# A change to a kernel

A Trainium2 kernel in raw Bass. Each change is traced through the code before it is run; then its result is given, and at the end why.

## The inputs

From the reference program:

~~~python
kernel_name = 'mk_prb_d2_jaxref_r8_2739e7'
~~~

The reference program's inputs, by name, type and shape:

~~~text
L0_attn_hidden_states: float32 [4, 512, 256]
L0_attn_w_qkv: float32 [768, 256]
L0_attn_b_qkv: float32 [768]
L0_attn_w_out: float32 [256, 256]
L0_attn_b_out: float32 [256]
L0_ffn_gate_weight: float32 [16, 256]
L0_ffn_w_gate: float32 [16, 256, 176]
L0_ffn_w_up: float32 [16, 256, 176]
L0_ffn_w_down: float32 [16, 176, 256]
L0_ffn_ws_gate: float32 [256, 352]
L0_ffn_ws_up: float32 [256, 352]
L0_ffn_ws_down: float32 [352, 256]
L1_attn_w_qkv: float32 [384, 256]
L1_attn_b_qkv: float32 [384]
L1_attn_w_out: float32 [256, 256]
L1_attn_b_out: float32 [256]
L1_ffn_W1: float32 [7, 256, 256]
L1_ffn_Wg: float32 [7, 256, 256]
L1_ffn_W2: float32 [7, 256, 256]
L1_ffn_Ws1: float32 [256, 256]
L1_ffn_Wsg: float32 [256, 256]
L1_ffn_Ws2: float32 [256, 256]
L1_ffn_gate_w: float32 [256, 7]
L1_ffn_gate_b: float32 [7]
L1_ffn_biases: float32 [7]
~~~

## The kernel

This version passes the check below. Parts that the changes do not touch are left out, as marked.

~~~python
import concourse.bass as bass
from concourse import mybir
from contextlib import ExitStack
P = 128
B, S, H = 4, 512, 256
T = B * S
TT = T // P
KH = H // P
QT = S // P
E0, TOP0, F0, FS0 = 16, 4, 176, 352
E1, TOP1, F1 = 7, 3, 256
NE, TOP, F = (E0, E1), (TOP0, TOP1), (F0, F1)
# ... lines 13 to 16 left out
WD = 2 * KH * P + H
# ... lines 18 to 20 left out
WE1 = KH * 2 * WD
NCH1 = (E1 + 1) * KH
NFS0, NFS1 = 3, F1 // P
NG, R, HD = 8, 4, 8
# ... lines 25 to 39 stand in the diff
    with ctx:
        i32, u32 = mybir.dt.int32, mybir.dt.uint32
        def place(name, col, shape, dt=f32):
            return nc.alloc_sbuf_tensor_at(name, shape, dt, offset=SBUF0 + 4 * col)
        def sem(name):
            return ctx.enter_context(nc.semaphore(name))
        SM, M = 4096, 6688
        x = place("x", 0, [P, TT, H])
        const = place("const", SM, [P, CF])
        bias = place("bias", SM + 832, [P, BF])
        st = place("st", SM + 1368, [P, TT, 6])
        mv = place("mv", SM + 1464, [P, TT, 2])
        zero = place("zero", SM + 1496, [P, 2])
# ... lines 53 to 55 left out
        slot = [place(f"slot{l}", SM + 2144 + 64 * l, [P, TT * TOP[l]], i32) for l in range(2)]
# ... lines 57 to 61 left out
        xt0, xn0, aw0, work0 = M + 2960, M + 11152, M + 15280, M + 19440
        stg0, buf0 = M + 34816, M + 38464
        xn1, xt1, aw1, on1 = M + 20528, M + 24656, M + 34912, M + 40576
        rt1 = on1 + 2048
# ... lines 66 to 73 stand in the diff
            e, k = NE[l], TOP[l]
            shapes = {"r8": [TT, 8], "m8": [TT, 8], "i8": [TT, 8], "fi": [TT, k], "oh": [TT, k, e], "mask": [TT, e],
                      "tmp": [TT, k, e], "scan0": [25, e], "scan1": [25, e], "base": [TT, e], "cmpb": [2 * NPAIR[l] * e]}
            return {n: place(f"{n}_{l}", cols[n], [P] + s, u32 if n == "i8" else f32) for n, s in shapes.items()}
# ... lines 78 to 96 left out
        hb = [place(f"hb{l}", a + 3592, [P, 2, F1]) for l, (a, c) in enumerate(two)]
        hbh = [place(f"hbh{l}", c, [P, 2, 2 * KH, P], f32r) for l, (a, c) in enumerate(two)]
        hbl = [place(f"hbl{l}", c + 1024, [P, 2, 2 * KH, P], f32r) for l, (a, c) in enumerate(two)]
        yb = [place(f"yb{l}", c + 2048, [P, 2, 2, H]) for l, (a, c) in enumerate(two)]
        yg = [place(f"yg{l}", M, [P, B, TOP[l], QT, H]) for l in range(2)]
        shared = (work0 + 4608, M + 12288)
        hs_hi = [place(f"hs_hi{l}", c, [P, 4, S], f32r) for l, c in enumerate(shared)]
        hs_lo = [place(f"hs_lo{l}", c + 2048, [P, 4, S], f32r) for l, c in enumerate(shared)]
        sgs = [place(f"sgs{l}", c + 4096, [P, 2, S]) for l, c in enumerate(shared)]
# ... lines 106 to 114 stand in the diff
        fills = const[:, CF0 + 2 * P + 96:CF0 + 2 * P + 96 + NJ]
        token = const[:, CF - 5 - TT:CF - 5]
        choice = const[:, CF - 5:CF - 1]
        upper = const[:, CF - 1:CF]
        bq0, bq1 = bias[:, 0:6], bias[:, 6:9]
        gate_b, route_b = bias[:, 9:9 + E1], bias[:, 9 + E1:9 + 2 * E1]
        bo = [bias[:, BF - (2 - i) * H:BF - (1 - i) * H] for i in range(2)]
        def carve(tensor):
            at = [0]
            def take(*shape):
                n = 1
                for s in shape:
                    n *= s
                ap = tensor[:, at[0]:at[0] + n]
                at[0] += n
                if len(shape) == 2:
                    ap = ap.rearrange("p (a b) -> p a b", b=shape[1])
                if len(shape) == 3:
                    ap = ap.rearrange("p (a b c) -> p a b c", b=shape[1], c=shape[2])
                return ap
            return take
        def attention_weights(l, aw, nq, ng):
            take = carve(awr[l])
            a = [take(aw), take(aw)]
            q0, o0 = KH * ng, KH * ng + KH * nq
            return [(w[:, q0:o0].rearrange("p (k n) -> p k n", k=KH),
# ... lines 141 to 149 stand in the diff
        v_hi, v_lo = tr(QT, H), tr(QT, H)
        p_hi, p_lo = tr(QT, S), tr(QT, S)
        c_hi, c_lo = tr(KH, S), tr(KH, S)
        vt = tf(KH, S)
        prob = tf(QT, S)
        sm = tf(4, QT)
        work_r1, work_f1 = place("work_r1", M, [P, 13824], f32r), place("work_f1", M + 13824, [P, 6704])
        tr, tf = carve(work_r1), carve(work_f1)
        qc_hi, qc_lo = tr(KH, S), tr(KH, S)
        kc_hi, kc_lo = tr(S), tr(S)
        qs = [tr(S) for _ in range(2)]
        qm = [tr(S) for _ in range(2)]
        km = [tr(R, S) for _ in range(4)]
        mz = tr(QT, R, 32)
        kv = tf(S)
        va = tf(QT, NG, 32)
        pt = [tf(R, S) for _ in range(2)]
# ... lines 167 to 173 stand in the diff
        s_raw, s_split, s_wh = sem("s_raw"), sem("s_split"), sem("s_wh")
        s_dve, s_xb, s_ve, s_rt = sem("s_dve"), sem("s_xb"), sem("s_ve"), sem("s_rt")
        s_xn, s_xnT, s_xh, s_xl = sem("s_xn"), sem("s_xnT"), sem("s_xh"), sem("s_xl")
        s_lg, s_ex, s_exd, s_lc = sem("s_lg"), sem("s_ex"), sem("s_exd"), sem("s_lc")
        a_pj, a_hi, a_lo, a_vt, a_vx = sem("a_pj"), sem("a_hi"), sem("a_lo"), sem("a_vt"), sem("a_vx")
        a_vh, a_vl, a_sc, a_m, a_n = sem("a_vh"), sem("a_vl"), sem("a_sc"), sem("a_m"), sem("a_n")
        a_e, a_r, a_p, a_pt, a_ph, a_pl = (sem(n) for n in ("a_e", "a_r", "a_p", "a_pt", "a_ph", "a_pl"))
        a_cx, a_ch, a_cl, a_o, a_y = (sem(n) for n in ("a_cx", "a_ch", "a_cl", "a_o", "a_y"))
        f_gu, f_s, f_h, f_hi, f_lo, f_dn, f_y = (sem(n) for n in ("f_gu", "f_s", "f_h", "f_hi", "f_lo", "f_dn", "f_y"))
        s_out = sem("s_out")
        m_mask, m_pre, m_tot, m_slot = (sem(n) for n in ("m_mask", "m_pre", "m_tot", "m_slot"))
        m_init, m_dc, m_scat = sem("m_init"), sem("m_dc"), sem("m_scat")
        m_ws, m_wsh, m_wsl = sem("m_ws"), sem("m_wsh"), sem("m_wsl")
        w_raw, w_hi, w_pool = [sem(f"w_raw{i}") for i in range(3)], sem("w_hi"), sem("w_pool")
        m_raw, m_whi, m_wlo, m_ps = [sem(f"m_raw{i}") for i in range(4)], sem("m_whi"), sem("m_wlo"), sem("m_ps")
        m_xb, m_st = ([sem(f"{n}{i}") for i in range(2)] for n in ("m_xb", "m_st"))
        m_ix, m_tx, m_xh, m_xl = (sem(n) for n in ("m_ix", "m_tx", "m_xh", "m_xl"))
        m_u, m_sg, m_h, m_pad = sem("m_u"), sem("m_sg"), sem("m_h"), sem("m_pad")
        m_th, m_hh, m_hl, m_d, m_y = (sem(n) for n in ("m_th", "m_hh", "m_hl", "m_d", "m_y"))
        m_yg, m_fin = [sem(f"m_yg{b}") for b in range(B)], sem("m_fin")
# ... lines 194 to 203 left out
        def scattered(l, n):
            return n + l * 16 * TT * TOP0
        def choices(l, n):
            return 2 * (n + l * TOP0)
# ... lines 208 to 214 stand in the diff
        b_nh, b_nl, b_o, b_y = (sem(n) for n in ("b_nh", "b_nl", "b_o", "b_y"))
        xg = [nc.dram_tensor(f"xg{l}", (ROWS[l], HX), f32, kind="Internal").ap() for l in range(2)]
        yk = [nc.dram_tensor(f"yk{l}", (TOP[l] * T + PAD, H), f32, kind="Internal").ap() for l in range(2)]
        block = ctx.enter_context(nc.Block())
        SPLIT_A0, SPLIT_A1 = 1, 3
        def expert0(e):
            return wexp[0][:, e * WE0:(e + 1) * WE0]
        def xt_bank(layer, b, k):
            return 2 * k + b if layer == 1 and b < 2 else 2 * b + k
# ... lines 224 to 236 stand in the diff
                sp.dma_start(x[:, b * QT:(b + 1) * QT, :],
                             x_in[b * S:(b + 1) * S, :].rearrange("(p t) h -> p t h", t=QT)).then_inc(s_x[b], 16)
            sp.dma_start(const[:], const_in).then_inc(s_c, 16)
            sp.dma_start(bias[:], bias_in).then_inc(s_c, 16)
            sp.dma_start(raw0[:], aw0_in).then_inc(s_raw, 16)
            sp.dma_start(ws_raw[:], ws0_in.rearrange("(f p) c -> p f c", p=P)).then_inc(m_ws, 16)
            sp.wait_ge(s_split, SPLIT_A0)
            for l in range(2):
                n = ROWS[l] // PAD
                sp.dma_start(xg[l].rearrange("(n p) h -> n p h", p=PAD),
                             pad_in[l * PAD:(l + 1) * PAD, :].unsqueeze(0).broadcast_to([n, PAD, HX])).then_inc(m_init, 16)
            def load_expert(e):
                if e >= 3:
                    sp.wait_ge(w_pool, e - 2)
                sp.dma_start(stage0[:, e % 3, :], moe0_in[e * P:(e + 1) * P, :]).then_inc(w_raw[e % 3], 16)
            def load_pair(l, j):
                if j >= 2:
                    sp.wait_ge(m_tx, pairs(l, j - 1))
                    sp.wait_ge(m_ix, pairs(l, j - 1))
                sp.dma_start(xb[l][:, j % 2], xg[l][j * 2 * P:(j + 1) * 2 * P, :].rearrange("(n p) h -> p n h", p=P)
                             ).then_inc(m_xb[j % 2], 16)
            def load_results(l, b, k):
                r = k * T + b * S
                sp.dma_start(yg[l][:, b, k], yk[l][r:r + S, :].rearrange("(p t) h -> p t h", t=QT)).then_inc(m_yg[b], 16)
            for e in range(4):
                load_expert(e)
            sp.wait_ge(m_scat, scattered(0, 16 * TT * TOP0))
# ... lines 264 to 268 left out
            for j in range(2, NPAIR[0]):
# ... lines 270 to 272 left out
                if j == 12:
                    sp.wait_ge(w_pool, E0)
                    sp.dma_start(raw1[0][:], aw1_in[:, 0:AWA]).then_inc(s_raw, 16)
                    sp.dma_start(raw1[1][:], aw1_in[:, AWA:AW1]).then_inc(s_raw, 16)
            for i in range(2):
                sp.wait_ge(m_st[i], pairs_by_two(0, 32, NPAIR[0] // 2))
# ... lines 279 to 290 stand in the diff
            for n in range(4):
                load_weights(n)
            sp.wait_ge(m_scat, scattered(1, 16 * TT * TOP1))
            sp.wait_ge(b_nt, 2 * B)
# ... lines 295 to 303 left out
            for i in range(2):
                sp.wait_ge(m_st[i], pairs_by_two(1, 32, len(range(i, NPAIR[1], 2))))
# ... lines 306 to 308 left out
            for b in range(B):
                sp.wait_ge(f_y, batches(1, b + 1))
                sp.wait_ge(m_fin, b + 1)
                sp.dma_start(out[b * S:(b + 1) * S, :].rearrange("(p t) h -> p t h", t=QT),
                             x[:, b * QT:(b + 1) * QT, :]).then_inc(s_out, 16)
            sp.wait_ge(s_out, 16 * B)
        @block.gpsimd
        def _(pool):
            nc.gpsimd.memset(zero[:, 0:1], 0.0).then_inc(s_zero, 1)
            nc.gpsimd.memset(zero[:, 1:2], -0.5).then_inc(s_zero, 1)
# ... lines 319 to 321 left out
            def root(layer, b):
                pool.wait_ge(s_ve, layer * B + b + 1)
                nc.gpsimd.tensor_tensor(rs[:, 2, b * QT:(b + 1) * QT], rs[:, 0, b * QT:(b + 1) * QT],
                                        zero[:, 1:2].broadcast_to([P, QT]), ALU.pow).then_inc(s_rt, 1)
            for b in range(B):
                root(0, b)
            def add_bias(layer):
                pool.wait_ge(s_xn, (layer + 1) * TT)
                nc.gpsimd.tensor_tensor(x[:], x[:], bo[layer].unsqueeze(1).broadcast_to([P, TT, H]),
                                        ALU.add).then_inc(s_xb, 1)
            def dispatch(l, n):
# ... lines 333 to 337 left out
                if t == 0:
# ... lines 339 to 342 left out
                    nc.gpsimd.tensor_tensor(column(0), token, choice[:, k:k + 1].broadcast_to([P, TT]), ALU.add).then_inc(m_dc, 1)
                    high(column(1), wk[l][:].rearrange("p (t k) -> p t k", k=TOP[l])[:, :, k]).then_inc(m_dc, 1)
                    pool.wait_ge(m_dc, choices(l, k + 1))
                at = t * TOP[l] + k
# ... lines 347 to 361 left out
            def add_results(l, b):
                pool.wait_ge(m_yg[b], 16 * (TOP[l] + l * TOP0))
                for k in (0, 2) if l == 0 else (1,):
                    nc.gpsimd.tensor_tensor(yg[l][:, b, k], yg[l][:, b, k], yg[l][:, b, k + 1], ALU.add).then_inc(m_ps, 1)
# ... lines 366 to 377 left out
            for j in range(NPAIR[0]):
# ... lines 379 to 381 left out
                if j == 16:
                    for i, c in enumerate((slice(0, AWA), slice(AWA, AW1))):
                        pool.wait_ge(s_wh, 2 + i)
                        nc.gpsimd.tensor_tensor(awr[1][:, AW1 + c.start:AW1 + c.stop], raw1[i][:],
                                                awr[1][:, c].bitcast(f32), ALU.subtract).then_inc(s_split, 1)
            for b in range(B):
                add_results(0, b)
# ... lines 389 to 400 stand in the diff
                    return w[:, 0:WD], w[:, WD:2 * WD]
# ... lines 402 to 408 stand in the diff
                    if 0 <= u < TT:
                        for i in range(TOP1):
                            dispatch(1, u * TOP1 + i)
# ... lines 412 to 422 left out
        def _(pe):
# ... lines 424 to 427 left out
            def tokens_t(layer, b):
                pe.wait_ge(s_xn, layer * TT + (b + 1) * QT)
                for k in range(KH):
                    for t in range(QT):
                        ins = nc.tensor.transpose(psum[:, xt_bank(layer, b, k), t * P:(t + 1) * P],
                                                  xn[layer][:, b * QT + t, k * P:(k + 1) * P], ident)
                    ins.then_inc(s_xnT, 1)
            def logits(layer, b, o):
                gate_hi, gate_lo = (w0_hi[2], w0_lo[2]) if layer == 0 else (w1_hi[2], w1_lo[2])
                tok = slice(b * S, (b + 1) * S)
                for k in range(KH):
                    ins = mm3(o, gate_hi[k], gate_lo[k], xt_hi[layer][:, k, tok], xt_lo[layer][:, k, tok], k == 0, k == KH - 1)
                ins.then_inc(s_lg, 1)
# ... lines 441 to 485 left out
            def pair_up(l, j, off):
# ... lines 487 to 490 left out
                for i in range(2):
                    o = psum[:, 2 * (j % 2) + i, 0:width]
                    for c in range(KH):
                        at = (c * width, WR0 + c * width) if l == 0 else (2 * c * WD, (2 * c + 1) * WD)
# ... lines 495 to 609 left out
            pe.wait_ge(s_split, SPLIT_A0)
# ... lines 611 to 640 left out
            tokens_t(1, 0)
            NP, NQ = NG * QT * R, NG * QT
            def project(n, b1, o):
                for i in range(KH):
                    ins = mm3(o, w1_hi[0][:, i, n * P:(n + 1) * P], w1_lo[0][:, i, n * P:(n + 1) * P],
                              xt_hi[1][:, i, bass.ts(b1, S)], xt_lo[1][:, i, bass.ts(b1, S)], i == 0, i == KH - 1)
                ins.then_inc(b_pj, 1)
            def values_by_key(o):
# ... lines 649 to 662 stand in the diff
                t, r = i // R, i % R
                nc.tensor.matmul(psum[:, 1 + i % 2, :], qs[g % 2][:, t * P:(t + 1) * P],
                                 km[g % 4][:, r, :], start=True, stop=True).then_inc(b_sn, 1)
            def scores_t(b, g, i):
# ... lines 667 to 672 left out
                ins.then_inc(b_st, 1)
            def values(b, g, t):
# ... lines 675 to 691 left out
                    ins = nc.tensor.transpose(psum[:, 0, t * P:(t + 1) * P],
                                              mz[:, t].rearrange("p r c -> p (r c)").bitcast(f32), ident)
                ins.then_inc(b_mt, 1)
# ... lines 695 to 707 stand in the diff
                        values(b, s - 2, QT - 2 + i // 2)
# ... lines 709 to 719 stand in the diff
                        pe.wait_ge(b_qm, b * NG + s)
                    if back:
                        if i in TRANSPOSED:
# ... lines 723 to 753 stand in the diff
                        pe.wait_ge(s_xl, 2 * B + (6 if n < 2 else 8))
                        logits(1, n, psum[:, 4 + n, :])
                if not front:
                    values(b, s - 1, QT - 2)
                    values(b, s - 1, QT - 1)
            def sequence(b, last):
                for s in range(2, NG + (1 if last else 2)):
                    stage(b, s, last)
                if last:
                    pe.wait_ge(b_on, b * NG + NG)
                    outputs_t(b, NG - 1)
            tokens_t(1, 1)
            tokens_t(1, 2)
            pe.wait_ge(s_split, SPLIT_A1)
            pe.wait_ge(s_xl, 2 * B + 2)
            project(2, 0, psum[:, 0, :])
# ... lines 770 to 785 stand in the diff
            stage(0, 1, False)
            sequence(0, False)
            with pe.Fori(1, B - 1) as b:
                sequence(b, False)
            sequence(B - 1, True)
            pe.wait_ge(b_on, B * NG + 1)
# ... lines 792 to 817 left out
        def _(act):
            def copy(o, i):
                return nc.scalar.copy(o, i)
            def high_parts(layer, b):
                for k in range(KH):
                    act.wait_ge(s_xnT, layer * 2 * B + b * KH + k + 1)
                    copy(xt_hi[layer][:, k, b * S:(b + 1) * S], psum[:, xt_bank(layer, b, k), :]).then_inc(s_xh, 1)
            def normalised(layer, b):
                act.wait_ge(s_nm, layer * B + b + 1)
                for t in range(b * QT, (b + 1) * QT):
                    nc.scalar.activation(xn[layer][:, t, 0:H], x[:, t, :], ACT.Identity, scale=rs[:, 4, t:t + 1],
                                         bias=rs[:, 7, t:t + 1]).then_inc(s_xn, 1)
            def logits(layer, b, o):
                act.wait_ge(s_lg, layer * B + b + 1)
                copy(lt[layer][:, b, :], o).then_inc(s_lt, 1)
# ... lines 833 to 835 left out
            def shared(l, nf):
                for j in range(B * nf):
# ... lines 838 to 840 left out
                    copy(hs_hi[l][:, j % 4, :], hhs[l][:, j % 2, :]).then_inc(f_hi, 1)
            def high_expert(e):
# ... lines 843 to 845 left out
                nc.scalar.activation(w[:, WR0 - H:WR0], r[:, WR0 - H:WR0], ACT.Identity, scale=upper).then_inc(w_hi, 1)
            def pair_high(l, j):
# ... lines 848 to 850 left out
                copy(xbh[l][:, j % 2].rearrange("p c t -> p (c t)"), psum[:, 4, :]).then_inc(m_xh, 1)
# ... lines 852 to 857 left out
            def hidden_high(l, j):
# ... lines 859 to 861 left out
                copy(hbh[l][:, j % 2].rearrange("p c t -> p (c t)"), psum[:, 5, :]).then_inc(m_hh, 1)
# ... lines 863 to 883 left out
            for b in range(B):
# ... lines 885 to 887 left out
                if b == 2:
                    act.wait_ge(s_raw, 16)
                    copy(awr[0][:, 0:AW0], raw0[:]).then_inc(s_wh, 1)
            def projections(b1, o0):
                for n in range(4):
                    act.wait_ge(a_pj, b1 * 6 + (n + 1))
                    nc.scalar.activation(qk_hi[:, n, :], psum[:, o0 + n, :], ACT.Identity, bias=bq0[:, n:n + 1]).then_inc(a_hi, 1)
            def values_projected(b1, o0):
                for n in (4, 5):
                    act.wait_ge(a_pj, b1 * 6 + (n + 1))
                    nc.scalar.activation(vt[:, n - 4, :], psum[:, o0 + n - 4, :], ACT.Identity, bias=bq0[:, n:n + 1]).then_inc(a_vt, 1)
            def values_by_key0(b1):
                for c in range(2):
                    act.wait_ge(a_vx, b1 * 2 + (c + 1))
                    copy(v_hi[:, 2 * c:2 * c + 2, :], psum[:, 6 + c, :].rearrange("p (t h) -> p t h", h=H)).then_inc(a_vh, 1)
            def attention0(b, last):
# ... lines 904 to 909 left out
                for t in range(QT):
                    act.wait_ge(a_pt, b * QT + (t + 1))
                    copy(p_hi[:, :, t * P:(t + 1) * P], psum[:, 4 + t, :].rearrange("p (c q) -> p c q", q=P)).then_inc(a_ph, 1)
                if not last:
                    values_projected(b + 1, 2)
                for c in range(KH):
                    act.wait_ge(a_cx, b * 2 + (c + 1))
                    copy(c_hi[:, c, :], psum[:, c, :]).then_inc(a_ch, 1)
# ... lines 918 to 921 left out
            for f in range(NFS0):
                copy(w_shared[0][f][:, 0, :], ws_raw[:, f, :]).then_inc(m_wsh, 1)
# ... lines 924 to 947 left out
            def more_experts(j):
                for e in {0: (9, 10), 1: (11,), 2: (12, 13), 3: (14,), 4: (15,)}.get(j, ()):
                    high_expert(e)
                if j == 18:
                    act.wait_ge(s_raw, 3 * 16)
                    for i, c in enumerate((slice(0, AWA), slice(AWA, AW1))):
                        copy(awr[1][:, c], raw1[i][:]).then_inc(s_wh, 1)
            routed(0, more_experts)
            for i in range(2):
                act.wait_ge(m_st[i], pairs_by_two(0, 32, NPAIR[0] // 2))
            for b in range(B):
# ... lines 959 to 987 stand in the diff
                    if isinstance(b, int) and (b, s, t) == (0, 2, 1):
                        gating_exp(E1, 2, TT)
                    if back:
                        g = s - 1
                        for h in range(2):
                            act.wait_ge(b_st, b * (2 * NG * QT) + ((g * QT + t) * 2 + h + 1))
                            if g * QT + t >= 2:
# ... lines 995 to 1019 stand in the diff
            normalised(1, B - 2)
            high_parts(1, 1)
            compact(2, 0, psum[:, 0, :], 0)
# ... lines 1023 to 1037 stand in the diff
                stage(0, s, False)
            with act.Fori(1, B - 1) as b:
                for s in range(2, NG + 2):
                    stage(b, s, False)
            for s in range(2, NG + 1):
                stage(B - 1, s, True)
            def weights_high(n):
# ... lines 1045 to 1051 left out
                copy(o, stage1[:, n % 4, :]).then_inc(m_whi, 1)
            act.wait_ge(m_scat, scattered(1, 16 * TT * TOP1))
            for n in range(2 * B):
                act.wait_ge(b_nt, n + 1)
                b, k = n // KH, n % KH
                copy(on_hi[:, k, b * S:(b + 1) * S], psum[:, n, :]).then_inc(b_nh, 1)
# ... lines 1058 to 1066 left out
        def _(dve):
# ... lines 1068 to 1073 left out
            def moments(layer, b):
# ... lines 1075 to 1081 left out
                v.tensor_scalar(rs[:, 0, tiles], mv[:, tiles, 1], EPS, None, ALU.add).then_inc(s_ve, 1)
            def root(layer, b):
# ... lines 1084 to 1090 left out
                v.scalar_tensor_tensor(out=rs[:, 7, tiles], in0=mv[:, tiles, 0], scalar=-1.0, in1=rstd,
                                       op0=ALU.mult, op1=ALU.mult).then_inc(s_nm, 1)
# ... lines 1093 to 1098 left out
            def take_logits(layer, ne):
                dve.wait_ge(s_lx, layer + 1)
                logits = psum[:, 4:8, :].rearrange("p b (t e) -> p (b t) e", e=P)[:, :, 0:ne]
                if layer == 0:
                    v.tensor_copy(lg[:, :, 0:ne], logits).then_inc(s_lc, 1)
                else:
                    v.tensor_tensor(lg[:, :, 0:ne], logits, gate_b.unsqueeze(1).broadcast_to([P, TT, ne]),
                                    ALU.add).then_inc(s_lc, 1)
# ... lines 1107 to 1168 left out
            def slot_steps(l):
# ... lines 1170 to 1228 left out
                at = q["cmpb"][0:1, :].rearrange("p (b e) -> p b e", e=e)
# ... lines 1230 to 1298 left out
            def projections(b1, o0):
                for n in range(4):
                    dve.wait_ge(a_hi, b1 * 4 + (n + 1))
                    v.scalar_tensor_tensor(out=qk_lo[:, n, :], in0=psum[:, o0 + n, :], scalar=bq0[:, n:n + 1],
                                           in1=qk_hi[:, n, :].bitcast(f32), op0=ALU.add, op1=ALU.subtract).then_inc(a_lo, 1)
# ... lines 1304 to 1311 left out
            dve.wait_ge(s_wh, 1)
            v.tensor_tensor(awr[0][:, AW0:2 * AW0], raw0[:], awr[0][:, 0:AW0].bitcast(f32),
                            ALU.subtract).then_inc(s_split, 1)
# ... lines 1315 to 1335 left out
            def values_by_key0(b1):
                for c in range(2):
                    dve.wait_ge(a_vh, b1 * 2 + (c + 1))
                    v.tensor_tensor(v_lo[:, 2 * c:2 * c + 2, :], psum[:, 6 + c, :].rearrange("p (t h) -> p t h", h=H),
                                    v_hi[:, 2 * c:2 * c + 2, :].bitcast(f32), ALU.subtract).then_inc(a_vl, 1)
            def attention0(b, last):
                for t in range(QT):
# ... lines 1343 to 1345 left out
                    v.tensor_scalar(sm[:, 1, t:t + 1], sm[:, 0, t:t + 1], -1.0 / 16.0, None, ALU.mult).then_inc(a_n, 1)
                for t in range(QT):
# ... lines 1348 to 1350 left out
                    v.tensor_scalar(prob[:, t, :], prob[:, t, :], sm[:, 3, t:t + 1], None, ALU.mult).then_inc(a_p, 1)
# ... lines 1352 to 1381 left out
                    low_parts(1, b - 2)
            root(1, B - 1)
            def clear():
                then(v.memset(va[:], 0.0))
# ... lines 1386 to 1393 stand in the diff
                else:
                    v.tensor_tensor(kc_lo[:], kv[:], kc_hi[:].bitcast(f32), ALU.subtract).then_inc(b_lo, 1)
            def values_by_key(b1, o):
                dve.wait_ge(b_vt, b1 + 1)
                v.tensor_copy(va[:, :, :, 0:HD], o.rearrange("p (t c) -> p t c", c=P)[:, :, 64:128]
                              .rearrange("p t (g d) -> p t g d", d=HD)).then_inc(b_va, 1)
            def normalise(b, g):
                dve.wait_ge(b_ox, b * NG + (g + 1))
                o = psum[:, 0, :].rearrange("p (q c) -> p q c", c=32)
                v.reciprocal(rec[:].unsqueeze(2), o[:, :, HD:HD + 1]).then_inc(b_rc, 1)
                dve.wait_ge(b_rc, b * NG + (g + 1))
                v.tensor_tensor(on[:, bass.ts(b, QT), g * 32:(g + 1) * 32].rearrange("p t (r d) -> p t r d", d=HD),
                                o[:, :, 0:HD].rearrange("p (t r) d -> p t r d", r=R),
                                rec[:].rearrange("p (t r) -> p t r", r=R).unsqueeze(3).broadcast_to([P, QT, R, HD]),
                                ALU.mult).then_inc(b_on, 1)
            def stage(b, s, last):
                front, following = not (last and s == NG), not last and s >= 1
                turn = turns(s, following)
                first = isinstance(b, int) and b == 0
                for i in range(QT * R):
# ... lines 1414 to 1419 left out
                    if i == turn["maxima"] + 1 and s >= 1:
                        dve.wait_ge(b_mt, b * NG + s)
                        v.tensor_tensor(qm[(s - 1) % 2], psum[:, 0, :], qs[(s - 1) % 2].bitcast(f32),
                                        ALU.add).then_inc(b_qm, 1)
                    if front:
                        dve.wait_ge(b_sn, b * NP + (s * QT * R + i + 1))
# ... lines 1426 to 1433 stand in the diff
                    dve.wait_ge(b_mx, b * NP + (s + 1) * QT * R)
                    if s >= 1:
                        dve.wait_ge(b_mt, b * NG + s)
                    m = mx[:, s % 2, :].unsqueeze(2)
                    z = mz[:].rearrange("p t r c -> p (t r) c")
                    v.tensor_scalar(z[:, :, 24:25], m, -1.0, None, ALU.mult).then_inc(b_m1, 1)
# ... lines 1440 to 1447 stand in the diff
            compact(1, 0, psum[:, 1, :], 2)
            v.memset(rec[:], 0.0).then_inc(b_on, 1)
            values_by_key(0, psum[:, 3, :])
# ... lines 1451 to 1454 left out
            take_logits(1, E1)
# ... lines 1456 to 1492 left out
def kernel(**inputs):
# ... lines 1494 to 1497 left out
    zeros = lambda *s: np.zeros(s, np.float32)
# ... lines 1499 to 1502 left out
    aw0 = np.concatenate([halves(a["L0_ffn_gate_weight"].T), halves(a["L0_attn_w_qkv"].T),
                          halves(a["L0_attn_w_out"].T)], 1)
    gate1 = np.concatenate([a["L1_ffn_gate_w"], zeros(H, 1)], 1)
    aw1 = np.concatenate([halves(gate1), halves(a["L1_attn_w_qkv"].T), halves(a["L1_attn_w_out"].T)], 1)
# ... lines 1507 to 1521 left out
    moe0 = moe0.reshape(E0 * P, WR0)
    pad = zeros(2 * PAD, HX)
    for l in range(2):
        pad[l * PAD:(l + 1) * PAD, H] = TOP[l] * T + np.arange(PAD)
# ... lines 1526 to 1546 stand in the diff
    const[:, CF0 + 2 * P + 16:CF0 + 2 * P + 96] = np.arange(80)
    const[:, CF0 + 2 * P + 96:CF0 + 2 * P + 96 + NJ] = np.arange(NJ) * P
    const[:, CF0 + 2 * P + 96] = -1.0
    const[:, CF - 5 - TT:CF - 5] = np.arange(TT) // QT * S + np.arange(P)[:, None] * QT + np.arange(TT) % QT
    const[:, CF - 5:CF - 1] = np.arange(4) * T
    const[64:P, CF - 1] = 1.0
    for e in range(E0):
        const[:, P + 1 + e * E0:P + 1 + e * E0 + e] = 1.0
    for e in range(E1):
        const[:, P + 1 + E0 * E0 + e * E1:P + 1 + E0 * E0 + e * E1 + e] = 1.0
    bias = np.concatenate([columns(a["L0_attn_b_qkv"]), columns(a["L1_attn_b_qkv"]),
                           np.broadcast_to(a["L1_ffn_gate_b"], (P, E1)),
# ... lines 1559 to 1565 stand in the diff
    for name, value in host.items():
        arrays[f"in_{name}"] = np.ascontiguousarray(value)
        args.append(nc.dram_tensor(f"in_{name}", value.shape, mybir.dt.float32, kind="ExternalInput").ap())
    args.append(nc.dram_tensor("out_0", (T, H), mybir.dt.float32, kind="ExternalOutput").ap())
    program(nc, *args)
    r = run_bass_kernel_spmd(nc, [arrays], core_ids=[0])
    return r.results[0]["out_0"].reshape(B, S, H)
~~~

## The check

Each version is built for the chip and then run in the instruction-level simulator with its race detector on. The run must end, and the outputs must be finite and agree with the reference within bounds. A version can fail by a data race, a semaphore race, a deadlock, NaN or inf, wrong values, a read of memory that it has not written, or a refusal by the build. The simulator fills memory that was never written with NaN and refuses most reads of bytes that still belong to an earlier tile. The race detector takes semaphore waits and drains, with what follows from them, as order. Queue order serves between TensorE's matmuls and transposes, except in the row-tile case below; on another engine it does not order a compute instruction's write after an earlier compute instruction's read, whatever the distance. It also counts as data races, when nothing orders them, two engines on one PSUM bank and 32-partition quadrant, reads included; two matmuls from different row tiles of one tiling mode into one bank and quadrant; and two Pool instructions in which different Q7 cores both read or both write the same 16 partitions, the cores being counted from each operand's start partition. A wait on an engine's compute instruction covers its earlier compute instructions. Most reads of SBUF or PSUM bytes last written under another tensor's name are refused, padding included.

## Change 1, to the kernel above

~~~diff
--- before.py
+++ after.py
@@ -25,15 +25,13 @@
 EPS = 1e-5
 AW0 = KH * 3 * H + KH * H + KH * E0
 AW1 = KH * (H + 2 * NG * HD) + KH * H + KH * (E1 + 1)
-NSELQ = 2 * 4 * P
-NSELK = 2 * NG * P
 NJ = T // P
 CF0 = P + 1 + E0 * E0 + E1 * E1 + R
 CF = CF0 + 2 * P + 16 + 80 + NJ + TT + 4 + 1
 AWA = AW1 - KH * H
 SBUF0 = 16512
 BF = 6 + 3 + 2 * E1 + 2 * H
-def program(nc, x_in, aw0_in, aw1_in, sel_in, ws0_in, moe0_in, moe1_in, pad_in, const_in, bias_in, out):
+def program(nc, x_in, aw0_in, aw1_in, ws0_in, moe0_in, moe1_in, pad_in, const_in, bias_in, out):
     f32, f32r = mybir.dt.float32, mybir.dt.float32r
     ALU, ACT, AX = mybir.AluOpType, mybir.ActivationFunctionType, mybir.AxisListType
     ctx = ExitStack()
@@ -66,8 +64,8 @@
         xt_hi = [place(f"xt_hi{l}", c, [P, KH, T], f32r) for l, c in enumerate((xt0, xt1))]
         xt_lo = [place(f"xt_lo{l}", c + 4096, [P, KH, T], f32r) for l, c in enumerate((xt0, xt1))]
         xn = [place(f"xn{l}", c, [P, TT, HX]) for l, c in enumerate((xn0, xn1))]
-        awr = [place("aw0", aw0, [P, 2 * AW0], f32r), place("aw1", aw1, [P, 2 * AW1 + NSELQ + NSELK], f32r)]
-        raw0, raw_sel = place("raw0", stg0, [P, AW0]), place("raw_sel", on1, [P, NSELQ + NSELK])
+        awr = [place("aw0", aw0, [P, 2 * AW0], f32r), place("aw1", aw1, [P, 2 * AW1], f32r)]
+        raw0 = place("raw0", stg0, [P, AW0])
         raw1 = [place("raw1_a", buf0 + 7176, [P, AWA]), place("raw1_b", aw1 + 2 * AW1, [P, AW1 - AWA])]
         on = place("on", on1, [P, TT, H])
         def areas(l, cols):
@@ -106,9 +104,8 @@
         hhs = [place(f"hhs{l}", c + 5120, [P, 2, S]) for l, c in enumerate(shared)]
         psum = ctx.enter_context(nc.psum_tensor("psum", [P, 8, 512], f32))
         ident = const[:, 0:P]
-        kone = const[:, P:P + 1]
         low = [const[:, P + 1:P + 1 + E0 * E0], const[:, P + 1 + E0 * E0:CF0 - R]]
-        head_rows = const[:, CF0 - R:CF0]
+        max_rows = const[:, CF0 - R:CF0]
         before, ones = const[:, CF0:CF0 + P], const[:, CF0 + P:CF0 + 2 * P]
         numbers = const[:, CF0 + 2 * P:CF0 + 2 * P + 16]
         blocks = const[:, CF0 + 2 * P + 16:CF0 + 2 * P + 96]
@@ -141,9 +138,7 @@
                      w[:, o0:aw].rearrange("p (k n) -> p k n", k=KH),
                      [w[:, k * ng:k * ng + P] for k in range(KH)]) for w in a], take
         (w0_hi, w0_lo), _ = attention_weights(0, AW0, 3 * H, E0)
-        (w1_hi, w1_lo), take = attention_weights(1, AW1, H + 2 * NG * HD, E1 + 1)
-        selq = take(2, 4, P)
-        selk = take(2, NG, P)
+        (w1_hi, w1_lo), _ = attention_weights(1, AW1, H + 2 * NG * HD, E1 + 1)
         work_r0, work_f0 = place("work_r0", work0, [P, 12288], f32r), place("work_f0", work0 + 12288, [P, 3088])
         tr, tf = carve(work_r0), carve(work_f0)
         qk_hi, qk_lo = tr(4, S), tr(4, S)
@@ -167,7 +162,6 @@
         ot = tf(S)
         mx = tf(2, QT * R)
         rec = tf(QT * R)
-        ks = tf(S)
         lt = [place("lt0", buf0 + 5088, [P, B, S]), work_f1[:, 1536:1536 + T].rearrange("p (b t) -> p b t", b=B)]
         s_x, s_c = [sem(f"s_xin{b}") for b in range(B)], sem("s_c")
         s_lt, s_lx, s_zero, s_nm = (sem(n) for n in ("s_lt", "s_lx", "s_zero", "s_nm"))
@@ -208,7 +202,7 @@
         def sums(l, b):
             return b if l == 0 else 2 * B + b
         b_pj, b_kv, b_hi, b_lo, b_vt, b_va = (sem(n) for n in ("b_pj", "b_kv", "b_hi", "b_lo", "b_vt", "b_va"))
-        b_sq, b_qs, b_sk, b_ks, b_sn, b_mx = (sem(n) for n in ("b_sq", "b_qs", "b_sk", "b_ks", "b_sn", "b_mx"))
+        b_qd, b_kd, b_sn, b_mx = (sem(n) for n in ("b_qd", "b_kd", "b_sn", "b_mx"))
         b_m1, b_m2, b_mt, b_qm, b_st, b_ex = (sem(n) for n in ("b_m1", "b_m2", "b_mt", "b_qm", "b_st", "b_ex"))
         b_km = sem("b_km")
         b_pv, b_ot, b_ox, b_rc, b_on, b_nt = (sem(n) for n in ("b_pv", "b_ot", "b_ox", "b_rc", "b_on", "b_nt"))
@@ -224,13 +218,13 @@
         def routes(b, s):
             return isinstance(b, int) and b == 0 and s == NG
         def turns(s, following):
-            if following and s == NG - 1:
-                return {"maxima": 1, "project": 4, "stack_k": 7, "stack_q": 10, "outputs": 14}
+            never = QT * R
             if s == NG + 1:
-                return {"maxima": 1, "values": 4, "stack_k": 6, "stack_q": 9, "outputs": 14, "project": QT * R}
-            if following and s in (NG - 3, NG - 2):
-                return {"maxima": 1, "stack_k": 5, "stack_q": 9, "outputs": 11, "project": 13}
-            return {"maxima": 1, "stack_k": 5, "stack_q": 9, "outputs": 14, "project": QT * R}
+                return {"maxima": 1, "project": never, "values": 4, "outputs": 14}
+            if following and NG - 3 <= s < NG:
+                return {"maxima": 1, "project": 13, "values": never, "outputs": 11}
+            return {"maxima": 1, "project": never, "values": never, "outputs": 14}
+        STACKED = 3 * R * 16
         @block.sync
         def _(sp):
             for b in range(B):
@@ -279,12 +273,32 @@
             for b in range(B):
                 load_results(0, b, 0)
                 load_results(0, b, 1)
-                if b == 1:
-                    sp.dma_start(raw_sel[:], sel_in).then_inc(s_raw, 16)
+            def stack_keys(u):
+                b, g = u // NG, u % NG
+                if g == 0:
+                    sp.wait_ge(b_lo, 3 * b + (2 if b else 1))
+                if u < 4:
+                    sp.wait_ge(b_km, u + 1)
+                else:
+                    sp.wait_ge(b_st, 2 * QT * (u - 3))
+                for r in range(R):
+                    for n, part in enumerate((kc_hi, kc_lo, kc_hi)):
+                        row = 32 * r + n * HD
+                        sp.dma_start(km[u % 4][row:row + HD, r, :], part[g * HD:(g + 1) * HD, :]).then_inc(b_kd, 16)
+            def stack_queries(u):
+                b, g = u // NG, u % NG
+                if g % 4 == 0:
+                    sp.wait_ge(b_lo, 3 * b + (3 if g else 1 if b else 2))
+                if u >= 2:
+                    sp.wait_ge(b_qm, u - 1)
+                for r in range(R):
+                    for n, part in enumerate((qc_hi, qc_hi, qc_lo)):
+                        row, at = 32 * r + n * HD, g % 4 * 32 + r * HD
+                        sp.dma_start(qs[u % 2][row:row + HD, :], part[at:at + HD, g // 4, :]).then_inc(b_qd, 16)
+            for u in range(B * NG):
+                stack_keys(u)
+                stack_queries(u)
             def load_weights(n):
-                if n == 0:
-                    sp.wait_ge(b_sq, B * NG)
-                    sp.wait_ge(b_sk, B * NG)
                 if n >= 4:
                     sp.wait_ge(m_wlo, n - 3)
                 sp.dma_start(stage1[:, n % 4, :], moe1_in[n * P:(n + 1) * P, :]).then_inc(m_raw[n % 4], 16)
@@ -389,12 +403,9 @@
                 if b:
                     root(1, b - 1)
             root(1, B - 1)
-            def key_copies(b, g):
-                pool.wait_ge(b_ks, b * NG + (g + 1))
-                for r in range(R):
-                    ins = nc.gpsimd.tensor_tensor(km[g % 4][:, r, :], ks, head_rows[:, r:r + 1].broadcast_to([P, S]),
-                                                  ALU.mult)
-                ins.then_inc(b_km, 1)
+            for n in range(4):
+                nc.gpsimd.tensor_tensor(km[n], zero[:, 0:1].unsqueeze(2).broadcast_to([P, R, S]),
+                                        max_rows.unsqueeze(2).broadcast_to([P, R, S]), ALU.add).then_inc(b_km, 1)
             def chunk(n):
                 if n < E1 * KH:
                     w = wexp[1][:, n * 2 * WD:(n + 1) * 2 * WD]
@@ -402,7 +413,6 @@
                 return w_shared[1][n - E1 * KH][:, 0, :], w_shared[1][n - E1 * KH][:, 1, :]
             for b in range(B):
                 for g in range(NG):
-                    key_copies(b, g)
                     if b == 0 and g == 1:
                         add_bias(1)
                     u = b * NG + g - 12
@@ -649,14 +659,6 @@
                 for t in range(QT):
                     ins = nc.tensor.transpose(o[:, t * P:(t + 1) * P], kv[:, t * P:(t + 1) * P], ident)
                 ins.then_inc(b_vt, 1)
-            def stack_q(g):
-                nc.tensor.matmul(psum[:, 0, :], selq[:, 0, g % 4, :], qc_hi[:, g % NG // 4, :], start=True, stop=False)
-                nc.tensor.matmul(psum[:, 0, :], selq[:, 1, g % 4, :], qc_lo[:, g % NG // 4, :],
-                                 start=False, stop=True).then_inc(b_sq, 1)
-            def stack_k(g):
-                nc.tensor.matmul(psum[:, 0, :], selk[:, 0, g % NG, :], kc_hi[:], start=True, stop=False)
-                nc.tensor.matmul(psum[:, 0, :], selk[:, 1, g % NG, :], kc_lo[:],
-                                 start=False, stop=True).then_inc(b_sk, 1)
             def scores(b, g, i):
                 if not (isinstance(b, int) and b * NG + g == 0 and i < 2):
                     pe.wait_ge(b_mx, b * NP + (g * QT * R + i - 1))
@@ -695,13 +697,14 @@
             TRANSPOSED = (3, 4, 6, 7, 10, 11, 13, 15)
             VALUED = (8, 12)
             def stage(b, s, last):
-                front, back, stacks = not (last and s == NG), s >= 1, not (last and s >= NG - 1)
+                front, back = not (last and s == NG), s >= 1
                 following = not last and s >= 1
                 turn = turns(s, following)
                 for i in range(QT * R):
                     if i == 0:
                         if front:
-                            pe.wait_ge(b_km, b * NG + (s + 1))
+                            pe.wait_ge(b_kd, b * (NG * STACKED) + (s + 1) * STACKED)
+                            pe.wait_ge(b_qd, b * (NG * STACKED) + (s + 1) * STACKED)
                     if front:
                         scores(b, s, i)
                     if i in (0, 2) and s >= 2:
@@ -709,11 +712,9 @@
                     if i == turn["maxima"] and back:
                         if s == 2:
                             pe.wait_ge(b_on, b * NG + 1)
-                        if s <= 2:
-                            pe.wait_ge(b_qs, b * NG + (s + 1))
-                        elif not last and s in (NG - 2, NG - 1):
+                        if not last and s in (NG - 2, NG - 1, NG):
                             pe.wait_ge(b_lo, b * 3 + (s - (NG - 2) + 4))
-                        else:
+                        elif s >= 3:
                             pe.wait_ge(b_on, b * NG + (s - 1))
                         maxima_t(b, s - 1)
                     if i == TRANSPOSED[0] and back:
@@ -723,31 +724,18 @@
                             scores_t(b, s - 1, TRANSPOSED.index(i))
                         if i in VALUED:
                             values(b, s - 1, VALUED.index(i))
-                    projects = following and NG - 3 <= s < NG
-                    if i == turn["project"] and projects:
-                        if s < NG - 1:
-                            pe.wait_ge(b_on, b * NG + s)
-                        project(s - (NG - 3), b + 1, psum[:, 0, :])
+                    if i == turn["project"]:
+                        pe.wait_ge(b_on, b * NG + s)
+                        project((0, 2, 1)[s - (NG - 3)], b + 1, psum[:, 0, :])
                     if s == NG + 1 and i == turn["values"]:
                         values_by_key(psum[:, 0, :])
-                    if i == turn["stack_k"] and stacks:
-                        if projects and s == NG - 1:
-                            pe.wait_ge(b_hi, b * 3 + 6)
-                            pe.wait_ge(b_lo, b * 3 + 6)
+                    if i == turn["outputs"] and s >= 2:
                         if s == NG + 1:
                             pe.wait_ge(b_va, b + 2)
-                        stack_k(s + 1)
-                    if i == turn["stack_q"] and stacks:
-                        pe.wait_ge(b_ks, b * NG + (s + 2))
-                        stack_q(s + 1)
-                    if i == turn["outputs"] and s >= 2:
-                        if stacks:
-                            pe.wait_ge(b_qs, b * NG + (s + 2))
                         if routes(b, s):
                             pe.wait_ge(m_tot, layers(1, 1))
                         outputs_t(b, s - 2)
                     if routes(b, s) and i == 12:
-                        pe.wait_ge(b_qs, b * NG + (s + 2))
                         prefix(1, 0)
                     if s == 0 and i in (3, 6, 9, 12):
                         n = (3, 6, 9, 12).index(i)
@@ -770,16 +758,10 @@
             project(0, 0, psum[:, 2, :])
             pe.wait_ge(s_xl, 2 * B + 4)
             project(1, 0, psum[:, 1, :])
-            pe.wait_ge(b_lo, 1)
-            pe.wait_ge(s_wh, 4)
-            stack_k(0)
             pe.wait_ge(b_kv, 1)
             values_by_key(psum[:, 3, :])
-            pe.wait_ge(b_ks, 1)
+            tokens_t(1, B - 1)
             pe.wait_ge(b_lo, 3)
-            stack_q(0)
-            tokens_t(1, B - 1)
-            pe.wait_ge(b_qs, 1)
             stage(0, 0, False)
             logits_by_token(1)
             pe.wait_ge(s_lc, 2)
@@ -959,29 +941,25 @@
                 for k in (2, 3):
                     r = k * T + b * S
                     act.dma_start(yg[0][:, b, k], yk[0][r:r + S, :].rearrange("(p t) h -> p t h", t=QT)).then_inc(m_yg[b], 16)
-            def compact(n, b1, o, at=None):
-                act.wait_ge(b_pj, b1 * 3 + ((n if at is None else at) + 1))
+            def compact(n, b1, o, at):
+                act.wait_ge(b_pj, b1 * 3 + (at + 1))
+                if not (isinstance(b1, int) and b1 == 0):
+                    if n < 2:
+                        act.wait_ge(b_qd, b1 * (NG * STACKED) - (1 - n) * (NG // 2) * STACKED)
+                    else:
+                        act.wait_ge(b_kd, b1 * (NG * STACKED))
                 if n < 2:
                     nc.scalar.activation(qc_hi[:, n, :], o, ACT.Identity, bias=bq1[:, n:n + 1]).then_inc(b_hi, 1)
                 else:
                     nc.scalar.activation(kv[:], o, ACT.Identity, bias=bq1[:, 2:3]).then_inc(b_kv, 1)
                     nc.scalar.activation(kc_hi[:], o, ACT.Identity, bias=bq1[:, 2:3]).then_inc(b_hi, 1)
-            def stack_q(b, g):
-                act.wait_ge(b_sq, b * NG + (g + 1))
-                copy(qs[g % 2], psum[:, 0, :]).then_inc(b_qs, 1)
-            def stack_k(b, g):
-                act.wait_ge(b_sk, b * NG + (g + 1))
-                if g >= 1:
-                    act.wait_ge(b_km, b * NG + g)
-                nc.scalar.activation(ks, psum[:, 0, :], ACT.Identity, bias=kone).then_inc(b_ks, 1)
             def outputs(b, g):
                 act.wait_ge(b_pv, b * (NG * QT) + (g + 1) * QT)
                 if g >= 1:
                     act.wait_ge(b_ox, b * NG + g)
                 copy(ot[:], psum[:, 7, :]).then_inc(b_ot, 1)
             def stage(b, s, last):
-                back, stacks = s >= 1, not (last and s >= NG - 1)
-                following = not last and s >= 1
+                back, following = s >= 1, not last and s >= 1
                 if s >= 2:
                     outputs(b, s - 2)
                 for t in range(QT):
@@ -995,25 +973,10 @@
                                 act.wait_ge(b_pv, b * (NG * QT) + (g * QT + t - 1))
                             nc.scalar.activation(pt[t % 2][:, 2 * h:2 * h + 2, :], psum[:, 3 + 2 * h:5 + 2 * h, :],
                                                  ACT.Exp, scale=float(HD) ** -0.5).then_inc(b_ex, 1)
-                    if following and s == NG - 1:
-                        if t == 0:
-                            compact(2, b + 1, psum[:, 0, :])
-                        if t == 1:
-                            stack_k(b, s + 1)
-                        if t == 2:
-                            stack_q(b, s + 1)
-                    elif stacks:
-                        if t == 0:
-                            stack_k(b, s + 1)
-                        if t == 1:
-                            stack_q(b, s + 1)
-                        if t == 2 and following and s in (NG - 3, NG - 2):
-                            compact(s - (NG - 3), b + 1, psum[:, 0, :])
+                    if t == 2 and following and NG - 3 <= s < NG:
+                        compact((0, 2, 1)[s - (NG - 3)], b + 1, psum[:, 0, :], s - (NG - 3))
                 if last and s == NG:
                     outputs(b, s - 1)
-            act.wait_ge(s_split, SPLIT_A1)
-            act.wait_ge(s_raw, 4 * 16)
-            copy(awr[1][:, 2 * AW1:2 * AW1 + NSELQ + NSELK], raw_sel[:]).then_inc(s_wh, 1)
             normalised(1, 0)
             normalised(1, 1)
             high_parts(1, 0)
@@ -1023,15 +986,9 @@
             compact(0, 0, psum[:, 2, :], 1)
             high_parts(1, 2)
             normalised(1, B - 1)
-            stack_k(0, 0)
             compact(1, 0, psum[:, 1, :], 2)
-            stack_q(0, 0)
             high_parts(1, 3)
-            logits(1, 0, psum[:, 4, :])
-            stack_k(0, 1)
-            logits(1, 1, psum[:, 5, :])
-            stack_q(0, 1)
-            for b in range(2, B):
+            for b in range(B):
                 logits(1, b, psum[:, 4 + b, :])
             stage(0, 1, False)
             for s in range(2, NG + 2):
@@ -1386,8 +1343,8 @@
                 v.memset(va[:, :, :, HD:HD + 1], 1.0)
                 then(v.memset(mz[:].bitcast(mybir.dt.uint32), 0))
             NP = NG * QT * R
-            def compact(n, b1, o, at=None):
-                dve.wait_ge(b_hi, b1 * 3 + ((n if at is None else at) + 1))
+            def compact(n, b1, o, at):
+                dve.wait_ge(b_hi, b1 * 3 + (at + 1))
                 if n < 2:
                     v.scalar_tensor_tensor(out=qc_lo[:, n, :], in0=o, scalar=bq1[:, n:n + 1],
                                            in1=qc_hi[:, n, :].bitcast(f32), op0=ALU.add, op1=ALU.subtract).then_inc(b_lo, 1)
@@ -1426,8 +1383,6 @@
                         v.reduce_max(mx[:, s % 2, i:i + 1], psum[:, 1 + i % 2, :], AX.X).then_inc(b_mx, 1)
                     if s == NG + 1 and i == turn["values"] + 1:
                         values_by_key(b + 1, psum[:, 0, :])
-                    if following and i == turn["project"] + 2 and s == NG - 1:
-                        compact(2, b + 1, psum[:, 0, :])
                     if i == turn["outputs"] + 1 and s >= 2:
                         normalise(b, s - 2)
                 if front:
@@ -1440,8 +1395,8 @@
                     dve.wait_ge(b_m1, b * NG + (s + 1))
                     v.scalar_tensor_tensor(out=z[:, :, 25:26], in0=m, scalar=-1.0, in1=z[:, :, 24:25].bitcast(f32),
                                            op0=ALU.mult, op1=ALU.subtract).then_inc(b_m2, 1)
-                if following and s in (NG - 3, NG - 2):
-                    compact(s - (NG - 3), b + 1, psum[:, 0, :])
+                if following and NG - 3 <= s < NG:
+                    compact((0, 2, 1)[s - (NG - 3)], b + 1, psum[:, 0, :], s - (NG - 3))
             compact(2, 0, psum[:, 0, :], 0)
             compact(0, 0, psum[:, 2, :], 1)
             clear()
@@ -1526,21 +1481,10 @@
     experts1 = np.concatenate([a["L1_ffn_W1"], a["L1_ffn_Wg"], a["L1_ffn_W2"]], 2).reshape(E1 * KH * P, WD)
     shared1 = shared(a["L1_ffn_Ws1"], a["L1_ffn_Wsg"], a["L1_ffn_Ws2"])
     moe1 = np.concatenate([experts1, shared1], 0)
-    selq, selk = zeros(P, 2, 4, P), zeros(P, 2, NG, P)
-    for r in range(R):
-        for d in range(HD):
-            for slot, part in enumerate((0, 0, 1)):
-                for j in range(4):
-                    selq[j * 32 + r * HD + d, part, j, 32 * r + slot * HD + d] = 1.0
-            for slot, part in enumerate((0, 1, 0)):
-                for g in range(NG):
-                    selk[g * HD + d, part, g, 32 * r + slot * HD + d] = 1.0
-    sel = np.concatenate([selq.reshape(P, -1), selk.reshape(P, -1)], 1)
     const = zeros(P, CF)
     const[:, 0:P] = np.eye(P, dtype=np.float32)
     for r in range(R):
-        const[32 * r:32 * r + 32, CF0 - R + r] = 1.0
-        const[32 * r + 3 * HD:32 * r + 3 * HD + 2, P] = 1.0
+        const[32 * r + 3 * HD:32 * r + 3 * HD + 2, CF0 - R + r] = 1.0
     const[:, CF0:CF0 + P] = np.triu(np.ones((P, P), np.float32), 1)
     const[:, CF0 + P:CF0 + 2 * P] = 1.0
     const[:, CF0 + 2 * P:CF0 + 2 * P + 16] = np.arange(16)
@@ -1559,7 +1503,7 @@
                            np.broadcast_to(a["L1_ffn_biases"], (P, E1)),
                            np.broadcast_to(a["L0_attn_b_out"], (P, H)),
                            np.broadcast_to(a["L1_attn_b_out"], (P, H))], 1)
-    host = {"x": a["L0_attn_hidden_states"].reshape(T, H), "aw0": aw0, "aw1": aw1, "sel": sel,
+    host = {"x": a["L0_attn_hidden_states"].reshape(T, H), "aw0": aw0, "aw1": aw1,
             "ws0": ws0, "moe0": moe0, "moe1": moe1, "pad": pad, "const": const, "bias": bias}
     nc = bacc.Bacc("TRN2", target_bir_lowering=False, num_devices=1)
     arrays, args = {}, []
~~~

### Trace

1. The diff, in order.
- Constants, signature: `NSELQ`, `NSELK` and `sel_in` go.
- `awr[1]` shrinks to `2 * AW1`; `raw_sel` goes.
- `kone` goes; `head_rows` becomes `max_rows`, on the same const columns.
- `selq`, `selk` and `ks` go.
- Semaphores `b_sq, b_qs, b_sk, b_ks` go; `b_qd, b_kd` come.
- `turns` is rewritten; `STACKED = 3 * R * 16`.
- SP: `stack_keys` and `stack_queries` DMA into `km[u % 4]` and `qs[u % 2]`; `load_weights` loses two waits.
- Pool: `key_copies` becomes four fills of `km`.
- PE: the stacking matmuls go; stages wait on `b_kd` and `b_qd`; projection order is (0, 2, 1).
- ACT: stacking evacuations and the `sel` copy go; `compact` waits on `b_qd` or `b_kd`.
- DVE: `compact` follows the new order.
- Host: `sel` goes; `max_rows` is 1.0 in rows 32r+24 and 32r+25.

2. Counts. `STACKED` = 3·4·16 = 192, and each call issues 4·3 = 12 DMAs of 16, so one unit adds exactly 192. Stage (b, s) waits for `b * 1536 + (s + 1) * 192` on both semaphores: 192 at unit 0, 2496 at b=1, s=4, and 6144 at the last unit. The totals agree with the calls.

3. Can SP deadlock? `stack_keys(0)` needs `b_lo` 1 and `b_km` 1; `stack_queries(0)` needs `b_lo` 2. The prologue compacts in order 2, 0, 1, so 2 means keys and query half 0 are split. For `u = 4`, keys wait `b_st` 8, given by stage 1's `scores_t`, and queries wait `b_qm` 3, given in stage 3. At u=8, keys wait `b_lo` 5 (half 0 at s=5, keys at s=6), and queries wait `b_lo` 4 and `b_qm` 7, given in stage 7. Stage (1, 0) runs as s=8, after both. No cycle here.

4. ACT's new waits: for b1=1, half 0 waits `b_qd >= 1536 - 768 = 768`, half 1 `b_qd >= 1536`, keys `b_kd >= 1536`. Half 0 runs at s=5. `stack_queries(3)` is the last reader of half 0, and 4·192 = 768. Could unit 4's increments help meet 768? `stack_queries(4)` waits `b_qm >= 3`, whose DVE add follows `maxima_t` in PE stage 3, itself after PE's wait for 768. That closes this one for queries.

5. Is the same protection present for units 0 and 1? In `stack_queries`, `if u >= 2` guards the wait, so unit 1 has only program order behind unit 0. In `stack_keys`, `if u < 4: sp.wait_ge(b_km, u + 1)` is met by Pool's fills, which do not depend on any key DMA. SP therefore issues keys 0, queries 0, keys 1, queries 1, keys 2 with no wait on any completion. Queries 2 waits `b_qm` 1, which comes only in stage 1, so at most keys 0 to 2 and queries 0 to 1 are outstanding when PE reaches stage 0.

6. PE at stage 0 executes `pe.wait_ge(b_kd, 192)` and `pe.wait_ge(b_qd, 192)`. With keys 1 and 2 in flight, up to 576 increments can arrive on `b_kd`. The Trainium skill's DMA page says two DMAs in flight sharing one semaphore can let a wait pass before the first has landed, because completion is not FIFO and idle engines' shares on HWDGE are written at once. An 8-partition by 512 operand has slowest dimension 8, so k=8 and 8 of the 16 increments of each DMA post immediately: keys 1 and 2 give 24·8 = 192 before any of their data lands. Can another wait order this? PE's preceding `b_lo` 3 comes from DVE compaction, not from these DMAs. Nothing orders keys 1 after PE's wait or after keys 0's completion. The value 192 can be met by different increments. The same holds on `b_qd` between queries 0 and 1. This is an unordered increment and wait on every schedule's dependency graph.

7. The passing code keeps such streams on split semaphores (`m_xb[j % 2]`, `w_raw[e % 3]`, `m_raw[n % 4]`), so it offers no counterexample; the new pair has one semaphore per stream.

8. `km` bytes: Pool fills all 128 partitions with 0 + `max_rows`, `[P, R, S]`; then the DMA writes rows 32r to 32r+23 of slot r. Rows 24 and 25 keep ones, other blocks keep zeros. `b_km` orders fill before DMA. Reuse waits `2 * QT * (u - 3)` on `b_st`, the reads of unit u-4. Its `scores` reads are earlier on PE, so they are covered.

9. `qs` bytes: the DMA writes rows 32r to 32r+23 only. Who writes rows 32r+24 to 32r+31? Before, ACT copied the whole PSUM bank. Now the printed writers of `qs` are the DMAs alone; `clear()` sets `va` and `mz`. `scores` reads `qs[g % 2][:, ...]` on all 128 partitions, and DVE adds all of `qs` into `qm`. `qs[0]` sits at M+3072, inside `yg0` (M to M+16384), so the eight rows hold bytes last written as `yg0`. That read would be refused too, at the first matmul of stage 0, just after the two waits of step 6.

10. Remaining places. Query mapping: part rows `g % 4 * 32 + r * HD` of half `g // 4` match old `selq`; keys hi, lo, hi against queries hi, hi, lo match old slots. DMA f32r to f32r does not cast. PE projection at turn 13 into bank 0 follows outputs at 11 and waits `b_on` b·8+s, the normalise of group s-2. The removed `s_wh` 4 wait guarded only `sel`. `load_weights` now follows SP's last stack calls in queue order, and the tensor once at `on1` is gone.

11. Two faults stand in stage 0 of layer 1. The shared semaphore fault is at PE's `wait_ge(b_kd, 192)`, and the unwritten `qs` rows are at the matmul following it. In PE's program the wait comes first, so the expected report is a semaphore race; the stale read is close behind, and would be met first if the detector let these waits through.

Verdict before the run: it fails with a semaphore race (chance of passing: 3 in 100).

### Result

The version was refused by the build.

~~~text
ValueError: only gpsimd can initiate dmas that cast (dtypes that differ, or float32r to float32r), but attempted to cast in_=AP(tensor=SBTensorHandle(name='work_r1_140', shape=VecI64([128, 13824]), dtype=dt.float32r, base_partition=0, manual_sbuf_range=(43264, 98560), manual_base_name='work_r1', donated_from=None), offset=2048, ap=[[13824, 8], [1, 512]], const_val=None, runtime_checks=(), dep_tracking_offset=None) to out=AP(tensor=SBTensorHandle(name='work_r1_140', shape=VecI64([128, 13824]), dtype=dt.float32r, base_partition=0, manual_sbuf_range=(43264, 98560), manual_base_name='work_r1', donated_from=None), offset=5120, ap=[[13824, 8], [1, 512]], const_val=None, runtime_checks=(), dep_tracking_offset=None)
  line 1514, in kernel: program(nc, *args)
  line 228, in program: @block.sync
  line 299, in _: stack_keys(u)
  line 287, in stack_keys: sp.dma_start(km[u % 4][row:row + HD, r, :], part[g * HD:(g + 1) * HD, :]).then_inc(b_kd, 16)
~~~

## Trying a fix

The message refuses the key copy in `stack_keys(u)`: source `kc_hi` at offset 2048 and destination `km[0]` at 5120 are both float32r, which counts as a cast, and `@block.sync` may not cast. Change 1 added that copy and the same slip in `stack_queries`. Both ends need `.bitcast(f32)`, which moves the same bits. Behind it stand two more faults. As steps 5 and 6 found, units share one semaphore while several are in flight; with one per slot, `b_st` or `b_qm` orders each reuse after the reads of that slot. As step 9 found, nothing writes query rows 32r+24 to 32r+31, which must be zero; Pool can fill `qs` before `b_km`. The removed waits in `load_weights` had also covered the reads of `qc` and `kc`; full stack counts restore that, a likely need only, since `stage1`'s place is left out.

~~~diff
--- before.py
+++ after.py
@@ -203,5 +203,6 @@
             return b if l == 0 else 2 * B + b
         b_pj, b_kv, b_hi, b_lo, b_vt, b_va = (sem(n) for n in ("b_pj", "b_kv", "b_hi", "b_lo", "b_vt", "b_va"))
-        b_qd, b_kd, b_sn, b_mx = (sem(n) for n in ("b_qd", "b_kd", "b_sn", "b_mx"))
+        b_sn, b_mx = sem("b_sn"), sem("b_mx")
+        b_qd, b_kd = [sem(f"b_qd{i}") for i in range(2)], [sem(f"b_kd{i}") for i in range(4)]
         b_m1, b_m2, b_mt, b_qm, b_st, b_ex = (sem(n) for n in ("b_m1", "b_m2", "b_mt", "b_qm", "b_st", "b_ex"))
         b_km = sem("b_km")
@@ -285,5 +286,6 @@
                     for n, part in enumerate((kc_hi, kc_lo, kc_hi)):
                         row = 32 * r + n * HD
-                        sp.dma_start(km[u % 4][row:row + HD, r, :], part[g * HD:(g + 1) * HD, :]).then_inc(b_kd, 16)
+                        sp.dma_start(km[u % 4][row:row + HD, r, :].bitcast(f32),
+                                     part[g * HD:(g + 1) * HD, :].bitcast(f32)).then_inc(b_kd[u % 4], 16)
             def stack_queries(u):
                 b, g = u // NG, u % NG
@@ -295,9 +297,15 @@
                     for n, part in enumerate((qc_hi, qc_hi, qc_lo)):
                         row, at = 32 * r + n * HD, g % 4 * 32 + r * HD
-                        sp.dma_start(qs[u % 2][row:row + HD, :], part[at:at + HD, g // 4, :]).then_inc(b_qd, 16)
+                        sp.dma_start(qs[u % 2][row:row + HD, :].bitcast(f32),
+                                     part[at:at + HD, g // 4, :].bitcast(f32)).then_inc(b_qd[u % 2], 16)
             for u in range(B * NG):
                 stack_keys(u)
                 stack_queries(u)
             def load_weights(n):
+                if n == 0:
+                    for q in b_qd:
+                        sp.wait_ge(q, B * (NG // 2) * STACKED)
+                    for q in b_kd:
+                        sp.wait_ge(q, B * (NG // 4) * STACKED)
                 if n >= 4:
                     sp.wait_ge(m_wlo, n - 3)
@@ -404,4 +412,7 @@
                     root(1, b - 1)
             root(1, B - 1)
+            for n in range(2):
+                nc.gpsimd.tensor_tensor(qs[n], zero[:, 0:1].broadcast_to([P, S]),
+                                        zero[:, 0:1].broadcast_to([P, S]), ALU.add)
             for n in range(4):
                 nc.gpsimd.tensor_tensor(km[n], zero[:, 0:1].unsqueeze(2).broadcast_to([P, R, S]),
@@ -704,6 +715,6 @@
                     if i == 0:
                         if front:
-                            pe.wait_ge(b_kd, b * (NG * STACKED) + (s + 1) * STACKED)
-                            pe.wait_ge(b_qd, b * (NG * STACKED) + (s + 1) * STACKED)
+                            pe.wait_ge(b_kd[s % 4], b * (NG // 4 * STACKED) + (s // 4 + 1) * STACKED)
+                            pe.wait_ge(b_qd[s % 2], b * (NG // 2 * STACKED) + (s // 2 + 1) * STACKED)
                     if front:
                         scores(b, s, i)
@@ -946,7 +957,9 @@
                 if not (isinstance(b1, int) and b1 == 0):
                     if n < 2:
-                        act.wait_ge(b_qd, b1 * (NG * STACKED) - (1 - n) * (NG // 2) * STACKED)
+                        for q in b_qd:
+                            act.wait_ge(q, b1 * (NG // 2 * STACKED) - (1 - n) * (NG // 4) * STACKED)
                     else:
-                        act.wait_ge(b_kd, b1 * (NG * STACKED))
+                        for q in b_kd:
+                            act.wait_ge(q, b1 * (NG // 4 * STACKED))
                 if n < 2:
                     nc.scalar.activation(qc_hi[:, n, :], o, ACT.Identity, bias=bq1[:, n:n + 1]).then_inc(b_hi, 1)
~~~

The float32 views remove the cast. Per-slot counts of 192 put every later increment behind `b_st` or `b_qm` of that slot's previous unit, and the zero fill precedes the `b_km` increments on Pool. The main risk is that the build may want float32r producers for float32r matmul operands, which a float32 DMA is not. Other risks are the registers for new loop counts and left-out lines that relied on the removed waits. Together they leave the outcome about even. Chance of passing: 54 in 100.

The patched version passed the check.

The run confirms the patch as a whole: it builds and passes (it was not run on a chip). It cures the refusal. The new `load_weights` waits rest on a guess at `stage1`'s place, which is left out; whether they add order that is not needed is not shown. "which must be zero" is too wide: of the eight rows, all but 32r+24 and 32r+25 meet zeros in `km`, so what is written there need only be finite.

## Why change 1 failed

The rule is in the message and in the Trainium skill's page on DMA bandwidth and descriptors: a cast during DMA belongs to GpSimd alone, and a float32r source is read as float32, so a float32r destination always casts. Before the change no DMA touched these operands: ACT copied into `qs`, and Pool wrote `km`.

The build stops before any race can be judged. Behind it a wait for a count of DMA increments needs every later increment ordered after the wait or after the increments it counted, and every byte that a matmul reads must have been last written under its own tensor's name.

On a chip. The build refuses this version, so no program exists and nothing reaches a chip.

The trace in hindsight. Step 10 went wrong: "DMA f32r to f32r does not cast". It took equal dtypes to mean a plain copy. The place line `[P, 13824], f32r`, the issuing `sp` and the skill's rule for casts would have shown the refusal. It also precedes any fault of a run, so step 11's ranking fell with it.

No run showed the other two findings, since the build stopped first and the patched version mends them together with the refusal. By the code they hold: the count of step 6, and the missing writer of step 9.

Step 7 speaks of streams whose count is waited on part-way with later DMAs in flight; that `s_c` and `m_init` each carry several DMAs on one semaphore does not by itself contradict it.

To carry over. When a copy moves from a compute engine to a DMA on the SP or ACT queue, look up the dtype of both operands as they are passed: dtypes that differ count as a cast there, and so does float32r to float32r. Check that build rule before ranking races.
